# Moving part of the one-hot key construction from the Vector engine to the Scalar engine

A Trainium2 kernel in raw Bass, reviewed for correctness before it was run.

## The reference

~~~python
import numpy as np
import jax
import jax.numpy as jnp
def _softmax(x, axis=-1):
    return jax.nn.softmax(x, axis=axis)
def _gelu(x):
    return jax.nn.gelu(x, approximate=True)
def _silu(x):
    return jax.nn.silu(x)
def _sigmoid(x):
    return jax.nn.sigmoid(x)
def _layernorm(x, axis=-1, eps=1e-05):
    m = jnp.mean(x, axis=axis, keepdims=True)
    v = jnp.var(x, axis=axis, keepdims=True)
    return (x - m) / jnp.sqrt(v + eps)
def _scatter_add(tgt, idx, src, axis=0):
    return tgt.at[idx].add(src)
def _segment_sum(src, seg, n):
    return jax.ops.segment_sum(src, seg, n)
kernel_name = 'mk_gnn_resnorm_d1_gnn_r8_f7e9a5'
def setup_inputs(seed: int=0):
    np.random.seed(seed)
    _w = jnp.asarray
    def _rec_inputs():
        import jax
        import jax.numpy as jnp
        _gk = jax.random.key(seed)
        x = -0.000202 + 1 * jax.random.normal(jax.random.fold_in(_gk, 1), (12500, 64), jnp.float32)
        src = jax.random.randint(jax.random.fold_in(_gk, 2), (400000,), 0, 12500, jnp.int32)
        dst = jax.random.randint(jax.random.fold_in(_gk, 3), (400000,), 0, 12500, jnp.int32)
        _o = jnp.argsort(dst, stable=True)
        src = src[_o]
        dst = dst[_o]
        edge_attr_64 = -8.16379e-05 + 0.999858 * jax.random.normal(jax.random.fold_in(_gk, 12), (400000, 64), jnp.float32)
        edge_weight1 = jax.random.uniform(jax.random.fold_in(_gk, 13), (400000, 1), jnp.float32, 0.0, 0.999999)
        return (x, src, dst, edge_attr_64, edge_weight1)
    x, src, dst, edge_attr_64, edge_weight1 = _rec_inputs()
    def _L0_gnn_setup():
        import jax, jax.numpy as jnp
        import numpy as np
        N_SRC = 12500
        N_DST = 12500
        N_EDGES = 200000
        HID = 64
        key = jax.random.key(seed)
        ks = jax.random.split(key, 7)
        feat_src = jax.random.normal(ks[0], (N_SRC, HID), dtype=jnp.float32)
        review_feat = jax.random.normal(ks[1], (N_EDGES, HID), dtype=jnp.float32)
        edge_w = jax.random.uniform(ks[2], (N_EDGES, 1), dtype=jnp.float32)
        bound = float(np.sqrt(6.0 / (HID + HID)))
        node_w = jax.random.uniform(ks[3], (HID, HID), dtype=jnp.float32, minval=-bound, maxval=bound)
        review_w = jax.random.uniform(ks[4], (HID, HID), dtype=jnp.float32, minval=-bound, maxval=bound)
        src_idx = jax.random.randint(ks[5], (N_EDGES,), 0, N_SRC, dtype=jnp.int32)
        dst_idx = jax.random.randint(ks[6], (N_EDGES,), 0, N_DST, dtype=jnp.int32)
        return {'feat_src': feat_src, 'review_feat': review_feat, 'edge_w': edge_w, 'node_w': node_w, 'review_w': review_w, 'src_idx': src_idx, 'dst_idx': dst_idx}
    _L0_gnn_all = _L0_gnn_setup()
    _L0_gnn_in = {k: v for k, v in _L0_gnn_all.items() if k in ('node_w', 'review_w')}
    del _L0_gnn_all
    return {'x': x, 'src': src, 'dst': dst, 'edge_attr_64': edge_attr_64, 'edge_weight1': edge_weight1, 'L0_gnn_node_w': _L0_gnn_in['node_w'], 'L0_gnn_review_w': _L0_gnn_in['review_w']}
def reference(x, src, dst, edge_attr_64, edge_weight1, L0_gnn_node_w, L0_gnn_review_w):
    import jax
    import jax.numpy as jnp
    def _L0_gnn_ref(feat_src, review_feat, edge_w, node_w, review_w, src_idx, dst_idx):
        import jax, jax.numpy as jnp
        import numpy as np
        N_SRC = 12500
        N_DST = 12500
        N_EDGES = 200000
        HID = 64
        h = feat_src @ node_w.T
        rf = review_feat @ review_w.T
        m = (h[src_idx] + rf) * edge_w
        return jax.ops.segment_sum(m, dst_idx, num_segments=N_DST)
    x = _layernorm(x + _L0_gnn_ref(x, edge_attr_64, edge_weight1, L0_gnn_node_w, L0_gnn_review_w, src, dst), axis=-1)
    return x
_drawn_inputs = setup_inputs
def setup_inputs(seed=0):
    import zlib
    import numpy as np
    out = dict(_drawn_inputs(seed))
    spreads = {}
    factors = {}
    for name, (base, spread) in spreads.items():
        noise = np.random.default_rng([zlib.crc32(name.encode()), seed]).standard_normal(out[name].shape)
        drawn = base * np.exp(spread * noise) if base else spread * noise
        out[name] = jnp.asarray(drawn.astype(out[name].dtype))
    for name, factor in factors.items():
        out[name] = (out[name] * factor).astype(out[name].dtype)
    return out
~~~

## The kernel before

This version passed the check below.

Parts that the change does not touch are left out, as marked.

~~~python
from collections import namedtuple
from contextlib import ExitStack
import concourse.bass as bass
from concourse import mybir
ALU = mybir.AluOpType
ACT = mybir.ActivationFunctionType
F32 = mybir.dt.float32
F16 = mybir.dt.float16
BF16 = mybir.dt.bfloat16
F32R = mybir.dt.float32r
I32 = mybir.dt.int32
I16 = mybir.dt.int16
U32 = mybir.dt.uint32
AX_X = mybir.AxisListType.X
P = 128
LO_BITS = 7
TILES = 25
CHUNK_SLOTS = 2
PARTS = 5
PART_BUFS = 3
WIN = 128
WIN_SHIFT = 7
W_HIGH = -(1 << 12)
SPAN = 7
UT = 16
PAD = 32
SUB = 8
FAR = -1000.0
LN_EPS = 1e-5
D = 3
GW = 21
RG = 6
ROUNDS = 20
GATHERED = 4
SUMMED = 6
SPILLS = 8
HOT_BUFS = 6
ATTR_BUFS = 2
NOWHERE = 1000.0
PORTIONS_AT = (4, 8, 12, 16, 20)
SUM_G, MULTIPLY_G, SUM_A, MULTIPLY_A, TURN = 4, 8, 12, 16, 8
def build(nc, x, src, dst, attr, weight, node_w, review_w, out):
    NODES, F = x.shape
    EDGES = src.shape[0]
    CHUNK = P * TILES
    ALL_CHUNKS = EDGES // CHUNK
    PER_PART = TILES // PARTS
    UNIT = UT * P
    HI = (NODES - 1) // P + 1
    QUADS = P // PAD
    STACK = UT // QUADS
    KEYS = HI * D
    NS = GW * D
    EVACS = GW // 2 + 1
    RW = RG * GW
    FIRST_NODE = NODES - ROUNDS * RW * D
    G_UNITS = ROUNDS * GATHERED
    FROM = G_UNITS * UNIT
    A_UNITS = (EDGES - FROM - 1) // UNIT + 1
    A_FROM = EDGES - A_UNITS * UNIT
    A_EXTRA = (FROM - A_FROM) // P
    SAMPLES = A_UNITS * UT
    ROW0 = A_FROM // P
    G_LANES, A_LANES = GATHERED * UT, SUMMED * UT
    LANES = max(G_LANES, A_LANES)
    BATCH = max(GATHERED, SUMMED)
    LAST_A = A_UNITS - (ROUNDS - 1) * SUMMED
    CELLS = 4
    SPILL_NS = SPILLS * D
    assert STACK * SUB == PAD and SPAN <= SUB
    assert EDGES == ALL_CHUNKS * CHUNK and 2 * F == P and EDGES % P == 0
    assert TILES == PARTS * PER_PART and WIN == 1 << WIN_SHIFT and P == 1 << LO_BITS
    assert GW % 2 == 1 and RG % 2 == 0 and RW % HOT_BUFS == 0 and RW <= P and CELLS * RW <= 512
    assert ROUNDS % 2 == 0 and ROUNDS >= 4 and KEYS % 2 == 0 and KEYS <= 512
    assert 0 < LAST_A <= SUMMED and G_UNITS <= P and A_UNITS <= P and SAMPLES % 4 == 0 and SAMPLES // 4 <= 512
    assert 0 <= A_EXTRA < UT and FIRST_NODE >= 0 and SPILLS % 2 == 0 and SPILLS <= GW
    MAX_WINDOWS = (NODES - 1) // WIN + 1
    ALL_WINDOWS = MAX_WINDOWS * ALL_CHUNKS
    J = 8
    edges = [*range(0, HI, J), HI]
    blocks = [(h, until - h) for h, until in zip(edges, edges[1:])]
    BLOCKS = len(blocks)
    ACT_BLOCKS = BLOCKS // 2 + 1
    BY_P = NODES // P
    with ExitStack() as ctx:
        def sb(name, shape, dt=F32):
            return ctx.enter_context(nc.sbuf_tensor(name, shape, dt))
        def ps(name, shape, dt=F32):
            return ctx.enter_context(nc.psum_tensor(name, shape, dt))
        def sem(name):
            return ctx.enter_context(nc.semaphore(name))
# ... lines 92 to 110 left out
        quad_of = sb("quad_of", [LANES, P])
        all_ones = sb("all_ones", [P, P])
        part_i = sb("part_i", [P, 2], I32)
        part_f = sb("part_f", [P, 3])
# ... lines 115 to 122 left out
        a_slot_hot = sb("a_slot_hot", [P, WIN])
        g_slots = sb("g_slots", [P, 2 * F])
        a_slots = sb("a_slots", [P, F])
        sample_tab = sb("sample_tab", [P, SAMPLES], I16)
        compared = sb("compared", [RW, SAMPLES], BF16)
        b_all = sb("b_all", [RW, ROUNDS])
        bias_all = sb("bias_all", [RW, ROUNDS])
        start_all = sb("start_all", [RW, ROUNDS])
        over_all = sb("over_all", [RW, ROUNDS])
        less = sb("less", [RW, 4])
        row_i = sb("row_i", [RW, 1], I32)
        run_i = sb("run_i", [RW, 1], I32)
        dst_row = sb("dst_row", [RW, P], I32)
        run_src = sb("run_src", [RW, P], I32)
        run_dst = sb("run_dst", [RW, P], I32)
        run_w = sb("run_w", [RW, P])
        off = sb("off", [RW, P])
        off2 = sb("off2", [RW, P])
        KEY, LO, W_LOW, W_TOP = range(CELLS)
        packed = sb("packed", [P, CELLS, P])
        cols = [sb(f"cols{b}", [P, CELLS, RW]) for b in range(2)]
        hot_key = [sb(f"hot_key{b}", [P, KEYS], F32R) for b in range(HOT_BUFS)]
        hot_lo = [sb(f"hot_lo{b}", [P, 2, P], F32R) for b in range(HOT_BUFS)]
        tri = sb("tri", [RW, RW])
        rank = sb("rank", [RW, 2, ROUNDS])
        chosen = sb("chosen", [RW, SPILLS, ROUNDS])
        taken = sb("taken", [RW, SPILLS, ROUNDS])
        spill_of = sb("spill_of", [RW, 2, SPILLS])
        lane_bad = sb("lane_bad", [RW, 1])
        spill_b = sb("spill_b", [SPILLS, 2])
        spill_i = sb("spill_i", [SPILLS, 1], I32)
        spill_tab = sb("spill_tab", [1, SPILLS], I32)
        bad_tab = sb("bad_tab", [1, 4])
        column = sb("column", [P, WIN])
        count16 = sb("count16", [P, KEYS], F16)
        ident = sb("ident", [P, P])
        eps = sb("eps", [P, 1])
        g_tab = sb("g_tab", [1, G_UNITS], I32)
        a_tab = sb("a_tab", [1, A_UNITS], I32)
        flag_tab = sb("flag_tab", [1, 1], I32)
        ok_tab = sb("ok_tab", [1, 1], I32)
        w_t = sb("w_t", [2 * F, 2 * F])
        w_mean = sb("w_mean", [2 * F, 1])
        x_total = packed[:, 0, 0:HI]
        room = counts[:, :, :, :].rearrange("p b h n -> p (b h n)")
        ROOM = 2 * HI * NS
        def part(at, np_, shape, dt=F32):
# ... lines 170 to 172 left out
            flat = room[0:np_, at:at + size]
            flat = flat.bitcast(dt) if dt != F32 else flat
            return at + size, flat.rearrange("p (a b) -> p a b", a=shape[0])
        at, u_dst = part(0, G_UNITS, [UT, P], I32)
        at, u_lo_hi = part(at, G_UNITS, [2, UT])
# ... lines 178 to 256 left out
        run_ready = sem("run_ready")
        runs_landed = sem("runs_landed")
        prep_step = sem("prep_step")
        prepared = sem("prepared")
        turned = sem("turned")
        cols_ready = sem("cols_ready")
        gathered = [sem(f"gathered{s}") for s in range(GATHERED)]
        g_attr_landed = [sem(f"g_attr_landed{s}") for s in range(ATTR_BUFS)]
        a_attr_landed = [sem(f"a_attr_landed{s}") for s in range(ATTR_BUFS)]
        g_hot_made = sem("g_hot_made")
        a_hot_made = sem("a_hot_made")
        g_slot_hot_made = sem("g_slot_hot_made")
        a_slot_hot_made = sem("a_slot_hot_made")
        g_summed = sem("g_summed")
        a_summed = sem("a_summed")
        g_copied = sem("g_copied")
        a_copied = sem("a_copied")
        g_multiplied = sem("g_multiplied")
        a_multiplied = sem("a_multiplied")
        added = sem("added")
        hot_ready = sem("hot_ready")
        counted = sem("counted")
        counts_read = sem("counts_read")
        x_summed = sem("x_summed")
        x_added = sem("x_added")
        spill_step = sem("spill_step")
        spill_totals = sem("spill_totals")
        spill_ranked = sem("spill_ranked")
        spill_chosen = sem("spill_chosen")
        spill_found = sem("spill_found")
        spill_ready = sem("spill_ready")
        spill_landed = sem("spill_landed")
        spill_checked = sem("spill_checked")
        spill_bad = sem("spill_bad")
        ok_ready = sem("ok_ready")
        gathers_begun = sem("gathers_begun")
        general_go = sem("general_go")
        general_done = sem("general_done")
        chunk_dst_loaded = sem("chunk_dst_loaded")
        chunk_cols = sem("chunk_cols")
        chunk_turned = sem("chunk_turned")
        chunk_tables = sem("chunk_tables")
        src_landed = [sem(f"src_landed{s}") for s in range(CHUNK_SLOTS)]
# ... lines 300 to 320 left out
        def by_partition(dram, c):
            return dram[bass.ds(c * CHUNK, CHUNK)].rearrange("(p k) -> p k", k=TILES)
        weights = weight.rearrange("e a -> (e a)")
        def is_narrow(eng):
            return eng.value_load(flag_tab[0:1, 0:1], min_val=0, max_val=1)
        def is_ok(eng):
            eng.wait_ge(ok_ready, 1)
            return eng.value_load(ok_tab[0:1, 0:1], min_val=0, max_val=1)
        Round = namedtuple("Round", "r p")
        def first(at, g):
            return at.r * RW + g * GW
        def evacs_before(at, g):
            return at.r * (RG * EVACS) + g * EVACS
        def group_no(at, g):
            return at.r * RG + g
        def windows_of(at, g):
            return SPILLS if isinstance(at.r, int) and at.r == ROUNDS - 1 and g == RG else GW
        def a_units(at):
            return LAST_A if isinstance(at.r, int) and at.r == ROUNDS - 1 else SUMMED
        PER_ROUND = GATHERED + SUMMED + 2 * RG
        BEGUN_ADDS = 3
# ... lines 342 to 447 left out
        def _(pool):
# ... lines 449 to 462 left out
            def gather_row(q):
# ... lines 464 to 468 left out
                ).then_inc(row_landed, 16)
            def gather_runs_to(tiles, index, landed):
                for tile, dram in zip(tiles, (src, dst, weights)):
                    pool.indirect_dma_start(
# ... lines 473 to 561 left out
        def _(dve):
# ... lines 563 to 591 left out
            def take_src(q, p):
                dve.wait_ge(g_read, q + 1)
                dve.tensor_copy(g_src_cols[p][:, :], g_turn_ps[:, 0:G_LANES]).then_inc(src_ready, 1)
            def make_hot_of(hot_tile, cols_tile, i, made, n):
                hot = hot_tile[:, :, 0:QUADS * PAD].rearrange("p q (j c) -> p q j c", j=QUADS)[:, :, :, 0:SPAN]
                shape = [P, STACK, QUADS, SPAN]
                rel, w = (cols_tile[:, n_, i * UT:(i + 1) * UT].rearrange("p (q j) -> p q j", q=STACK)
                          .unsqueeze(3).to_broadcast(shape) for n_ in range(2))
                number = column[:, 0:SPAN].unsqueeze(1).unsqueeze(1).to_broadcast(shape)
                dve.tensor_tensor(hot, number, rel, ALU.is_equal).then_inc(made, 1)
                dve.wait_ge(made, n * 2 + 1)
                dve.tensor_tensor(hot, hot, w, ALU.mult).then_inc(made, 1)
            def make_g_hot(at, i):
                u = at.r * GATHERED + i
# ... lines 606 to 630 left out
            def add_a(at, i):
                u = at.r * SUMMED + i
                base = dve.value_load(a_tab[0:1, bass.ds(u, 1)], min_val=0, max_val=NODES - 1)
                dve.wait_ge(added, adds_before(at, i) + (1 if i < GATHERED else 0))
                dve.wait_ge(a_multiplied, u + 2)
                dve.tensor_tensor(sums[F:2 * F, bass.ds(base, WIN)], sums[F:2 * F, bass.ds(base, WIN)], a_window_ps,
                                  ALU.add).then_inc(added, 1)
            def add_x(at, g):
# ... lines 639 to 641 left out
                for half in range(2):
                    dve.wait_ge(added, before + half)
                    made = dve.tensor_tensor(to, to, x_ps[half * F:(half + 1) * F, 0:NS], ALU.add)
                    made.then_inc(added, 1)
            def add_spills():
                before = adds_before(Round(ROUNDS - 1, 1), RG)
                dve.wait_ge(x_summed, ROUNDS * RG + 2)
                for s in range(SPILLS):
                    node = dve.value_load(spill_tab[0:1, s:s + 1], min_val=0, max_val=NODES - 1)
                    to = sums[0:F, bass.ds(node, D)]
                    for half in range(2):
                        dve.wait_ge(added, before + 2 * s + half)
                        dve.tensor_tensor(to, to, x_ps[half * F:(half + 1) * F, s * D:(s + 1) * D], ALU.add
                                          ).then_inc(added, 1)
                dve.wait_ge(added, before + 2 * SPILLS)
            def find_rows(q):
                half = 0.5 * SAMPLES - 1.0 + ROW0
# ... lines 659 to 673 left out
            def prepare_runs(n, b, before):
# ... lines 675 to 677 left out
                dve.tensor_scalar(t, dst_i, b, 1.0, ALU.subtract, ALU.subtract)
                dve.tensor_scalar(pack_i[:, KEY, :], src_i, LO_BITS, None, ALU.arith_shift_right)
                dve.tensor_scalar(pack_i[:, LO, :], src_i, P - 1, None, ALU.bitwise_and)
                dve.tensor_scalar(pack_i[:, W_TOP, :], w_i.bitcast(I32), W_HIGH, None, ALU.bitwise_and
# ... lines 682 to 685 left out
                dve.tensor_tensor(pack[:, W_LOW, :], w_i, pack[:, W_TOP, :], ALU.subtract)
                dve.scalar_tensor_tensor(pack[:, KEY, :], pack_i[:, KEY, :], float(D), t, ALU.mult, ALU.add
                                         ).then_inc(prep_step, 1)
                dve.wait_ge(prep_step, before + 2)
                dve.tensor_scalar(far, far, 1.5, NOWHERE, ALU.is_gt, ALU.mult).then_inc(prep_step, 1)
                dve.wait_ge(prep_step, before + 4)
                dve.scalar_tensor_tensor(pack[:, KEY, :], pack[:, KEY, :], 1.0, far, ALU.add, ALU.add
                                         ).then_inc(prepared, 1)
            def prepare(q):
                dve.wait_ge(runs_landed, (q + 1) * 48)
                if not isinstance(q, int) or q >= 1:
                    dve.wait_ge(turned, q)
                over = over_all[:, bass.ds(q, 1)]
                prepare_runs(RW, b_all[:, bass.ds(q, 1)], q * 5)
                dve.tensor_scalar(over, off[:, P - 1:P], 1.5, None, ALU.is_lt).then_inc(prep_step, 1)
                dve.wait_ge(prep_step, q * 5 + 5)
                dve.scalar_tensor_tensor(over, start_all[:, bass.ds(q, 1)], float(EDGES - P), over,
                                         ALU.is_lt, ALU.mult)
            def make_hot(at, g, k):
                h, j = (g * GW + k) % HOT_BUFS, (g % RG) * GW + k
                cols_ = cols[at.p if g < RG else 1 - at.p]
                n = first(at, g) + k
                if k == 0 and g % RG == 0:
                    dve.wait_ge(cols_ready, at.r + g // RG + 1)
                if not isinstance(n, int) or n >= HOT_BUFS:
                    dve.wait_ge(counted, n - HOT_BUFS + 1)
                dve.tensor_scalar(hot_key[h][:, :], count16[:, :], cols_[:, KEY, j:j + 1], None, ALU.is_equal)
                dve.scalar_tensor_tensor(
                    hot_lo[h][:, :, :], count16[:, 0:P].unsqueeze(1).to_broadcast([P, 2, P]), cols_[:, LO, j:j + 1],
                    cols_[:, W_LOW:W_TOP + 1, j].unsqueeze(2).to_broadcast([P, 2, P]), ALU.is_equal, ALU.mult
                ).then_inc(hot_ready, 1)
            spill_steps = 0
            def spill_did(ins):
                nonlocal spill_steps
                spill_steps += 1
                ins.then_inc(spill_step, 1)
                dve.wait_ge(spill_step, spill_steps)
            def total_spills():
                spill_did(dve.tensor_scalar(chosen[:, 0, :], start_all[:, :], float(EDGES - 2 * P), None, ALU.is_gt))
                dve.tensor_tensor_scan(rank[:, 0, :], all_ones[0:RW, 0:ROUNDS], over_all[:, :], 0.0, ALU.mult, ALU.add)
                spill_did(dve.tensor_tensor(chosen[:, 0, :], chosen[:, 0, :], over_all[:, :], ALU.mult))
                dve.tensor_reduce(lane_bad[:, :], chosen[:, 0, :], AX_X, ALU.add)
                dve.tensor_tensor(rank[:, 1, :], rank[:, 0, :], over_all[:, :], ALU.subtract).then_inc(spill_totals, 1)
            def choose_spills():
                dve.wait_ge(spill_ranked, 1)
                shape = [RW, SPILLS, ROUNDS]
                spill_did(dve.tensor_scalar(rank[:, 1, :], rank[:, 1, :], turn_ps[0:RW, 0:1], None, ALU.add))
                dve.tensor_scalar(bad_tab[:, 0:1], turn_ps[0:1, 1:2], float(SPILLS), None, ALU.is_gt)
                spill_did(dve.tensor_tensor(chosen[:, :, :], rank[:, 1, :].unsqueeze(1).to_broadcast(shape),
                                            column[0:RW, 0:SPILLS].unsqueeze(2).to_broadcast(shape), ALU.is_equal))
                spill_did(dve.tensor_tensor(chosen[:, :, :], chosen[:, :, :],
                                            over_all[:, :].unsqueeze(1).to_broadcast(shape), ALU.mult))
# ... lines 738 to 747 left out
            def find_spills():
                dve.wait_ge(spill_found, 1)
                dve.tensor_scalar(spill_b[:, 0:1], turn_ps[0:SPILLS, 1:2], -NOWHERE, None, ALU.add)
                dve.tensor_scalar(spill_tab[:, :], turn_ps[0:1, 2:2 + SPILLS], -NOWHERE, 0.0, ALU.add, ALU.max)
                dve.tensor_scalar(bad_tab[:, 1:2], turn_ps[0:1, 2 + SPILLS:3 + SPILLS], 0.0, None, ALU.is_gt)
                dve.tensor_scalar(spill_i[:, :], turn_ps[0:SPILLS, 0:1], float(P), float(EDGES - P), ALU.add, ALU.min
                                  ).then_inc(spill_ready, 1)
            def prepare_spills():
                dve.wait_ge(spill_landed, 48)
                prepare_runs(SPILLS, spill_b[:, 0:1], ROUNDS * 5)
                dve.tensor_scalar(spill_b[:, 1:2], off[0:SPILLS, P - 1:P], 1.5, None, ALU.is_lt).then_inc(spill_checked, 1)
            def judge_spills():
                dve.wait_ge(spill_bad, 1)
                spill_did(dve.tensor_scalar(bad_tab[:, 2:3], turn_ps[0:1, 0:1], 1.0, None, ALU.mult))
                spill_did(dve.tensor_reduce(bad_tab[:, 3:4], bad_tab[:, 0:3], AX_X, ALU.add))
                dve.tensor_scalar(ok_tab[:, :], bad_tab[:, 3:4], 0.0, None, ALU.is_equal).then_inc(ok_ready, 1)
            def add_chunk(c, s, r, first=None):
                base = dve.value_load(base_tab[0:1, 0, bass.ds(c, 1)], min_val=0, max_val=NODES - 1)
                if first is None:
                    first = dve.value_load(window_tab[0:1, 0, bass.ds(c, 1)], min_val=0, max_val=ALL_WINDOWS)
                until = dve.value_load(window_tab[0:1, 0, bass.ds(c + 1, 1)], min_val=0, max_val=ALL_WINDOWS)
                dve.wait_ge(edge_landed[s], (r + 1) * 48)
                dve.wait_ge(left_ready, first + c + 1)
                dve.tensor_scalar(dst_left[:, 0, :], dst_sb[:, s, :], lo_all[:, 0, bass.ds(c, 1)], None, ALU.subtract
                                  ).then_inc(left_ready, 1)
                with dve.Fori(first, until) as w:
                    dve.wait_ge(left_ready, w + c + 2)
                    for q in range(PARTS):
                        if q >= PART_BUFS:
                            dve.wait_ge(part_used[q - PART_BUFS], w + 1)
                        for i in range(PER_PART):
                            k = q * PER_PART + i
                            made = dve.tensor_scalar(scatter[:, q % PART_BUFS, i * WIN:(i + 1) * WIN], column[:, :],
                                                     dst_left[:, 0, k:k + 1], w_sb[:, s, k:k + 1],
                                                     ALU.is_equal, ALU.mult)
                        made.then_inc(scatter_ready[q], 1)
                    dve.wait_ge(window_summed, w + 1)
                    dve.wait_ge(window_added, w + 1)
# ... lines 786 to 817 left out
            def total_nodes():
                dve.wait_ge(x_tab_loaded, 32 if NODES % P else 16)
                for h0, j in blocks:
                    made = dve.tensor_reduce(x_total[:, h0:h0 + j], x_tab[:, h0:h0 + j, :], AX_X, ALU.add)
                made.then_inc(totals_ready, 1)
                dve.wait_ge(totals_ready, 1)
            def centre(b):
# ... lines 825 to 914 left out
            step(dve.tensor_reduce(worst[:, 0, 3:4], worst[:, 0, 0:3], AX_X, ALU.max))
            dve.tensor_scalar(flag_tab[:, 0:1], worst[:, 0, 3:4], 0.0, None, ALU.is_equal).then_inc(tables_ready, 1)
            dve.wait_ge(w_turned, 1)
            step(dve.tensor_reduce(w_mean[:, :], w_t_ps[:, 0:F], AX_X, ALU.add))
            step(dve.tensor_scalar(w_mean[:, :], w_mean[:, :], 1.0 / F, None, ALU.mult))
            for a in range(2):
                made = dve.tensor_scalar(w_t[:, a * F:(a + 1) * F], w_t_ps[:, 0:F], w_mean[:, 0:1], None, ALU.subtract)
            made.then_inc(w_t_ready, 1)
            dve.wait_ge(tables_ready, 1)
            narrow = is_narrow(dve)
            with dve.If(narrow == 1):
# ... lines 926 to 935 left out
                def step_of(at, g):
# ... lines 937 to 951 left out
                    for k in range(HOT_BUFS, GW + HOT_BUFS):
# ... lines 953 to 973 left out
                        if k == 24 and has_a:
                            add_a(at, g)
                            if later_a:
                                make_a_slot_hot(*next_unit(at, g, SUMMED))
                        if k < GW and k < windows_of(at, c):
                            make_hot(at, c, k)
                        elif k >= GW and not (last and c == RG):
                            make_hot(at, c + 1, k - GW)
                    add_x(at, g)
                def round_of(at):
                    for g in range(RG):
                        step_of(at, g)
                each_round(dve, round_of)
# ... lines 987 to 994 left out
                dve.memset(sums[:, :], 0.0).then_inc(general_go, 1)
                dve.wait_ge(general_go, 1)
                make_chunk_tables()
                until = each_chunk(dve, add_chunk)
                dve.wait_ge(window_added, until + 1)
                dve.sem_inc(general_done, 1)
            dve.sem_inc(sums_ready, 1)
            finish()
        @block.scalar
        def _(act):
            def read_g(q, p):
                act.wait_ge(g_turned, q + 1)
                act.activation(g_slot_dst[p][:, :], g_first_ps, ACT.Identity, bias=part_f[:, 1:2])
                act.activation(g_cols[p][:, :, :].rearrange("p n t -> p (n t)"), g_turn_ps[:, G_LANES:3 * G_LANES],
                               ACT.Copy).then_inc(g_read, 1)
            def read_a(q, p):
                act.wait_ge(a_turned, q + 1)
                act.activation(a_slot_dst[p][:, :], a_first_ps, ACT.Identity, bias=part_f[:, 1:2])
                act.activation(a_cols[p][:, :, :].rearrange("p n t -> p (n t)"), a_turn_ps, ACT.Copy).then_inc(a_read, 1)
            def read_cols(q, p, n=RW):
                act.wait_ge(turned, q + 1)
                act.activation(cols[p][:, :, 0:n], turn_ps[:, 0:CELLS * n].rearrange("p (q t) -> p q t", q=CELLS), ACT.Copy
                               ).then_inc(cols_ready, 1)
            def compare(q):
                if not isinstance(q, int) or q >= 1:
                    act.wait_ge(row_ready, q)
                act.activation(compared[:, :], sample_tab[0:RW, :], ACT.Sign, bias=bias_all[:, bass.ds(q, 1)],
                               accum_out=less[:, 0:1]).then_inc(compared_all, 1)
            def copy_g(at, i):
                u = at.r * GATHERED + i
                act.wait_ge(g_summed, u + 1 + GATHERED)
                act.wait_ge(g_multiplied, u + 1)
                act.activation(g_slots[:, :], g_slots_ps, ACT.Copy).then_inc(g_copied, 1)
            def copy_a(at, i):
                u = at.r * SUMMED + i
                act.wait_ge(a_summed, u + 1 + ATTR_BUFS)
                act.wait_ge(a_multiplied, u + 1)
                act.activation(a_slots[:, :], a_slots_ps, ACT.Copy).then_inc(a_copied, 1)
            def read_counts(at, g, e):
                n = min(2, windows_of(at, g) - 2 * e)
                act.wait_ge(counted, first(at, g) + (2 * e + n))
                no = group_no(at, g)
                if e == 0 and (not isinstance(no, int) or no >= 1):
                    act.wait_ge(x_summed, no)
                to = counts[:, g % 2, :, 2 * e * D:(2 * e + n) * D].rearrange("p h (a d) -> p a h d", d=D)
                act.activation(to, count_ps[(g + e) % 2][:, 0:n, 0:KEYS].rearrange("p a (h d) -> p a h d", d=D), ACT.Copy
                               ).then_inc(counts_read, 1)
            act.wait_ge(consts_ready, 1)
            read_g(0, 0)
            act.wait_ge(samples_spread, 1)
            for h in range(2):
                last = act.activation(sample_tab[:, h * (SAMPLES // 2):(h + 1) * (SAMPLES // 2)]
                                      .rearrange("p (a s) -> p a s", a=2),
                                      count_ps[h][:, :, 0:SAMPLES // 4], ACT.Copy)
            last.then_inc(samples_read, 1)
            act.wait_ge(samples_read, 1)
            compare(0)
            read_a(0, 0)
            act.wait_ge(u_dst_loaded, 16)
            act.dma_start(x_tab[:, 0:BY_P, :], x[0:BY_P * P, :].rearrange("(h l) f -> l h f", l=P)
                          ).then_inc(x_tab_loaded, 16)
            if BY_P < HI:
                act.dma_start(x_tab[0:NODES - BY_P * P, BY_P, :], x[BY_P * P:NODES, :]).then_inc(x_tab_loaded, 16)
            act.wait_ge(tables_ready, 1)
            with act.If(is_narrow(act) == 1):
                read_cols(0, 0)
                for e in range(EVACS):
                    read_counts(Round(0, 0), 0, e)
                def step_of(at, g):
                    last = is_last(at)
                    c = g + 1
                    evacs = (windows_of(at, c) + 1) // 2
                    for e in range(EVACS):
                        if e < evacs:
                            read_counts(at, c, e)
                        if e == 1 and g < GATHERED:
                            copy_g(at, g)
                        if e == 2 and g == 0 and not last:
                            compare(at.r + 1)
                        if e == 3:
                            if g == 1 and not last:
                                read_g(at.r + 1, 1 - at.p)
                            if g == 2 and not last:
                                read_a(at.r + 1, 1 - at.p)
                            if g == 4 and not last:
                                read_cols(at.r + 1, 1 - at.p)
                            if g == 3 and last:
                                read_cols(at.r + 1, 1 - at.p, SPILLS)
                        if e == 5 and g < a_units(at):
                            copy_a(at, g)
                def round_of(at):
                    for g in range(RG):
                        step_of(at, g)
                each_round(act, round_of)
            for n, (h0, j) in enumerate(blocks):
                act.wait_ge(out_added, n + 1)
                if n >= 2:
                    act.wait_ge(var_ready, n - 1)
                act.activation(square[:, n % 2, 0:j, :], x_tab[:, h0:h0 + j, :], ACT.Square).then_inc(squared, 1)
                act.wait_ge(var_ready, n + 1)
                act.activation(std[:, h0:h0 + j], var[:, h0:h0 + j], ACT.Sqrt, bias=eps[:, :], scale=1.0 / F
                               ).then_inc(std_ready, 1)
            for n, (h0, j) in enumerate(blocks[0:ACT_BLOCKS]):
                act.wait_ge(rstd_ready, n + 1)
                for h in range(h0, h0 + j):
                    last = act.activation(x_tab[:, h, :], x_tab[:, h, :], ACT.Copy, scale=rstd[:, h:h + 1])
                last.then_inc(act_scaled, 1)
        @block.tensor
        def _(pe):
            def turn_g(q):
                pe.wait_ge(g_prepared, q + 1)
                if not isinstance(q, int) or q >= 1:
                    pe.wait_ge(cols_ready, q)
                n = G_LANES
                pe.matmul(g_first_ps, quad_of[0:n, :], g_first_at[:, 0, :], start=True, stop=False)
                pe.matmul(g_first_ps, all_ones[0:n, :], g_first_at[:, 1, :], start=False, stop=True)
                for k, from_ in enumerate((g_src, g_rel, g_stage_w)):
                    done = pe.transpose(g_turn_ps[:, k * n:(k + 1) * n], from_[:, :], ident[0:n, 0:n])
                done.then_inc(g_turned, 1)
            def turn_a(q):
                pe.wait_ge(a_prepared, q + 1)
                pe.wait_ge(g_read, q + 1)
                pe.wait_ge(src_ready, q + 1)
                n = A_LANES if not isinstance(q, int) or q < ROUNDS - 1 else LAST_A * UT
                pe.matmul(a_first_ps, quad_of[0:n, :], a_first_at[0:n, 0, :], start=True, stop=False)
                pe.matmul(a_first_ps, all_ones[0:n, :], a_first_at[0:n, 1, :], start=False, stop=True)
                for k, from_ in enumerate((a_rel, a_stage_w)):
                    done = pe.transpose(a_turn_ps[:, k * A_LANES:k * A_LANES + n], from_[0:n, :], ident[0:n, 0:n])
# ... lines 1123 to 1130 left out
            def sum_rows(to, hot_tile, tiles):
                hot = hot_tile[:, :, :].rearrange("p q c -> p (q c)")
                for q in range(STACK):
                    for j in range(QUADS):
                        at = (q * QUADS + j) * PAD
                        done = pe.matmul(to[j * PAD:(j + 1) * PAD, :], hot[:, at:at + PAD], tiles[:, q * QUADS + j, :],
                                         start=(q == 0), stop=(q == STACK - 1))
                return done
            def sum_g(at, i):
                u, s = at.r * GATHERED + i, (at.p * GATHERED + i) % ATTR_BUFS
# ... lines 1141 to 1159 left out
            def multiply_a(at, i):
                u = at.r * SUMMED + i
                pe.wait_ge(a_copied, u + 2)
                pe.wait_ge(a_slot_hot_made, u + 1)
                pe.wait_ge(added, adds_before(at, i) + (1 if i < GATHERED else -2))
                pe.matmul(a_window_ps, a_slots[:, :], a_slot_hot[:, :], start=True, stop=True).then_inc(a_multiplied, 1)
            def sum_chunk(c, s, r, first=None):
                if first is None:
                    first = pe.value_load(window_tab[0:1, 0, bass.ds(c, 1)], min_val=0, max_val=ALL_WINDOWS)
                until = pe.value_load(window_tab[0:1, 0, bass.ds(c + 1, 1)], min_val=0, max_val=ALL_WINDOWS)
                with pe.Fori(first, until) as w:
                    pe.wait_ge(edge_landed[s], (r + 1) * 48)
                    pe.wait_ge(window_added, w + 1)
                    for k in range(TILES):
                        if k % PER_PART == 0:
                            pe.wait_ge(scatter_ready[k // PER_PART], w + 1)
                            pe.wait_ge(chunk_gathered[s][k // PER_PART], (r + 1) * (16 * PER_PART))
                        q, i = divmod(k, PER_PART)
                        done = pe.matmul(window_ps[:, 0:WIN], chunk_rows[:, s, k, :],
                                         scatter[:, q % PART_BUFS, i * WIN:(i + 1) * WIN],
                                         start=(k == 0), stop=(k == TILES - 1))
                        if i == PER_PART - 1 and q < PARTS - PART_BUFS:
                            done.then_inc(part_used[q], 1)
                    done.then_inc(window_summed, 1)
                return until
            def count_window(at, g, k):
                n, h = first(at, g) + k, (g * GW + k) % HOT_BUFS
                e = k // 2
                pe.wait_ge(hot_ready, n + 1)
                if k % 2 == 0:
                    before = evacs_before(at, g) + e
                    if not isinstance(before, int) or before >= 2:
                        pe.wait_ge(counts_read, before - 1)
                for i in range(2):
                    done = pe.matmul(count_ps[(g + e) % 2][:, k % 2, 0:KEYS], hot_lo[h][:, i, :], hot_key[h][:, :],
                                     start=(i == 0), stop=(i == 1))
                done.then_inc(counted, 1)
            def sum_x(at, g, pieces, n=NS):
                for hi in pieces:
                    if hi == 0:
                        no = group_no(at, g)
                        pe.wait_ge(counts_read, evacs_before(at, g) + (windows_of(at, g) + 1) // 2)
                        if not isinstance(no, int) or no >= 1:
                            pe.wait_ge(added, adds_before(at, g))
                    half = hi % 2
                    done = pe.matmul(x_ps[half * F:(half + 1) * F, 0:n], x_tab[:, hi, :], counts[:, g % 2, hi, 0:n],
                                     start=(hi < 2), stop=(hi >= HI - 2))
                    if hi == HI - 1:
                        done.then_inc(x_summed, 1)
            def multiply_out():
                pe.wait_ge(sums_ready, 1)
# ... lines 1211 to 1226 left out
            for n in range(4):
                done = pe.matmul(count_ps[n // 2][:, n % 2, 0:SAMPLES // 4], all_ones[0:A_UNITS, :],
                                 a_diag[:, n * (UT // 4):(n + 1) * (UT // 4), :].rearrange("p t u -> p (t u)"),
                                 start=True, stop=True)
# ... lines 1231 to 1246 left out
            with pe.If(is_narrow(pe) == 1):
                for k in range(GW):
                    count_window(Round(0, 0), 0, k)
                pe.wait_ge(x_tab_loaded, 32 if NODES % P else 16)
                def step_of(at, g):
                    last = is_last(at)
# ... lines 1253 to 1304 left out
            with pe.Else():
                pe.wait_ge(x_tab_loaded, 32 if NODES % P else 16)
            with pe.If(is_ok(pe) == 0):
                pe.wait_ge(chunk_cols, 1)
# ... lines 1309 to 1316 left out
INPUTS = ["x", "src", "dst", "edge_attr_64", "edge_weight1", "L0_gnn_node_w", "L0_gnn_review_w"]
def kernel(**inputs):
# ... lines 1319 to 1323 left out
    for name in INPUTS:
        a = np.ascontiguousarray(inputs[name])
        arrays[name] = a
        args.append(nc.dram_tensor(name, a.shape, mybir.dt.from_np(a.dtype), kind="ExternalInput").ap())
    out = nc.dram_tensor("out", arrays["x"].shape, F32, kind="ExternalOutput").ap()
# ... lines 1329 to 1332 left out
~~~

## The change

For five of the 21 windows in each group, the one-hot key tile `hot_key` is now built by ScalarE instead of VectorE, which takes work off the busier engine. ScalarE keeps a negated copy of the key columns in `neg_key`. It forms the distance |column − key| in `far_key` and turns that into 1 or 0 with Relu(1 − distance). `act_key_ready` tells TensorE when such a tile is complete, and `far_made` orders the two ScalarE steps.

~~~diff
--- before.py
+++ after.py
@@ -34,8 +34,9 @@
 GATHERED = 4
 SUMMED = 6
 SPILLS = 8
 HOT_BUFS = 6
+ACT_KEYS = (1, 5, 9, 13, 17)
 ATTR_BUFS = 2
 NOWHERE = 1000.0
 PORTIONS_AT = (4, 8, 12, 16, 20)
 SUM_G, MULTIPLY_G, SUM_A, MULTIPLY_A, TURN = 4, 8, 12, 16, 8
@@ -140,8 +141,10 @@
         off2 = sb("off2", [RW, P])
         KEY, LO, W_LOW, W_TOP = range(CELLS)
         packed = sb("packed", [P, CELLS, P])
         cols = [sb(f"cols{b}", [P, CELLS, RW]) for b in range(2)]
+        neg_key = [sb(f"neg_key{b}", [P, RW]) for b in range(2)]
+        far_key = sb("far_key", [P, KEYS], F16)
         hot_key = [sb(f"hot_key{b}", [P, KEYS], F32R) for b in range(HOT_BUFS)]
         hot_lo = [sb(f"hot_lo{b}", [P, 2, P], F32R) for b in range(HOT_BUFS)]
         tri = sb("tri", [RW, RW])
         rank = sb("rank", [RW, 2, ROUNDS])
@@ -274,8 +277,10 @@
         g_multiplied = sem("g_multiplied")
         a_multiplied = sem("a_multiplied")
         added = sem("added")
         hot_ready = sem("hot_ready")
+        far_made = sem("far_made")
+        act_key_ready = sem("act_key_ready")
         counted = sem("counted")
         counts_read = sem("counts_read")
         x_summed = sem("x_summed")
         x_added = sem("x_added")
@@ -708,9 +713,10 @@
                 if k == 0 and g % RG == 0:
                     dve.wait_ge(cols_ready, at.r + g // RG + 1)
                 if not isinstance(n, int) or n >= HOT_BUFS:
                     dve.wait_ge(counted, n - HOT_BUFS + 1)
-                dve.tensor_scalar(hot_key[h][:, :], count16[:, :], cols_[:, KEY, j:j + 1], None, ALU.is_equal)
+                if k not in ACT_KEYS:
+                    dve.tensor_scalar(hot_key[h][:, :], count16[:, :], cols_[:, KEY, j:j + 1], None, ALU.is_equal)
                 dve.scalar_tensor_tensor(
                     hot_lo[h][:, :, :], count16[:, 0:P].unsqueeze(1).to_broadcast([P, 2, P]), cols_[:, LO, j:j + 1],
                     cols_[:, W_LOW:W_TOP + 1, j].unsqueeze(2).to_broadcast([P, 2, P]), ALU.is_equal, ALU.mult
                 ).then_inc(hot_ready, 1)
@@ -1012,10 +1018,31 @@
                 act.activation(a_slot_dst[p][:, :], a_first_ps, ACT.Identity, bias=part_f[:, 1:2])
                 act.activation(a_cols[p][:, :, :].rearrange("p n t -> p (n t)"), a_turn_ps, ACT.Copy).then_inc(a_read, 1)
             def read_cols(q, p, n=RW):
                 act.wait_ge(turned, q + 1)
+                act.activation(neg_key[p][:, 0:n], turn_ps[:, KEY * n:(KEY + 1) * n], ACT.Copy, scale=-1.0)
                 act.activation(cols[p][:, :, 0:n], turn_ps[:, 0:CELLS * n].rearrange("p (q t) -> p q t", q=CELLS), ACT.Copy
                                ).then_inc(cols_ready, 1)
+            def keys_before(at, g, k):
+                return (at.r * RG + g) * len(ACT_KEYS) + sum(i < k for i in ACT_KEYS)
+            def make_key(at, g, k):
+                h, j = (g * GW + k) % HOT_BUFS, (g % RG) * GW + k
+                n, made = first(at, g) + k, keys_before(at, g, k)
+                neg = neg_key[at.p if g < RG else 1 - at.p]
+                if not isinstance(n, int) or n >= HOT_BUFS:
+                    act.wait_ge(counted, n - HOT_BUFS + 1)
+                act.activation(far_key[:, :], count16[:, :], ACT.Abs, bias=neg[:, j:j + 1]).then_inc(far_made, 1)
+                act.wait_ge(far_made, made + 1)
+                act.activation(hot_key[h][:, :], far_key[:, :], ACT.Relu, bias=all_ones[:, 0:1], scale=-1.0
+                               ).then_inc(act_key_ready, 1)
+            def keys_after(at, g, e):
+                for ahead in (2 * e + HOT_BUFS, 2 * e + HOT_BUFS + 1):
+                    at_g, at_k = g + ahead // GW, ahead % GW
+                    over = isinstance(at.r, int) and at.r * RG + at_g > ROUNDS * RG
+                    if e == EVACS - 1 and ahead > 2 * e + HOT_BUFS:
+                        continue
+                    if at_k in ACT_KEYS and not over and at_k < windows_of(at, at_g):
+                        make_key(at, at_g, at_k)
             def compare(q):
                 if not isinstance(q, int) or q >= 1:
                     act.wait_ge(row_ready, q)
                 act.activation(compared[:, :], sample_tab[0:RW, :], ACT.Sign, bias=bias_all[:, bass.ds(q, 1)],
@@ -1057,17 +1084,27 @@
                 act.dma_start(x_tab[0:NODES - BY_P * P, BY_P, :], x[BY_P * P:NODES, :]).then_inc(x_tab_loaded, 16)
             act.wait_ge(tables_ready, 1)
             with act.If(is_narrow(act) == 1):
                 read_cols(0, 0)
+                for w in ACT_KEYS:
+                    if w < HOT_BUFS:
+                        make_key(Round(0, 0), 0, w)
                 for e in range(EVACS):
                     read_counts(Round(0, 0), 0, e)
+                    keys_after(Round(0, 0), 0, e)
                 def step_of(at, g):
                     last = is_last(at)
                     c = g + 1
                     evacs = (windows_of(at, c) + 1) // 2
                     for e in range(EVACS):
                         if e < evacs:
                             read_counts(at, c, e)
+                            if not (last and c == RG):
+                                keys_after(at, c, e)
+                            else:
+                                for ahead in (2 * e + HOT_BUFS, 2 * e + HOT_BUFS + 1):
+                                    if ahead in ACT_KEYS and ahead < SPILLS:
+                                        make_key(at, c, ahead)
                         if e == 1 and g < GATHERED:
                             copy_g(at, g)
                         if e == 2 and g == 0 and not last:
                             compare(at.r + 1)
@@ -1185,8 +1222,10 @@
             def count_window(at, g, k):
                 n, h = first(at, g) + k, (g * GW + k) % HOT_BUFS
                 e = k // 2
                 pe.wait_ge(hot_ready, n + 1)
+                if k in ACT_KEYS:
+                    pe.wait_ge(act_key_ready, (at.r * RG + g) * len(ACT_KEYS) + ACT_KEYS.index(k) + 1)
                 if k % 2 == 0:
                     before = evacs_before(at, g) + e
                     if not isinstance(before, int) or before >= 2:
                         pe.wait_ge(counts_read, before - 1)
~~~

## The check

The check is the build for the chip, then a run in the instruction-level simulator with its race detector on. The run must end, and the outputs must be finite and agree with the reference within bounds. The ways it can end:

A. it passes
B. a data race: two accesses to the same memory (SBUF, PSUM or DRAM) that nothing orders, a PSUM bank conflict among them
C. a semaphore race: a wait that different increments can meet, or an increment or clear that is not ordered with a wait and can change what the wait sees
D. deadlock or hang: instructions wait on each other for ever, whether the build finds the cycle, the simulator stops, or the run times out
E. NaN or inf turns up in an output or on the way
F. wrong values: finite, but they differ from the reference by more than the check allows
G. a read of memory that was never written or still holds another tile's data, or an access out of bounds
H. the build refuses the kernel: no space, an operand or instruction that the hardware rules do not allow, or a check of the builder such as low-precision accumulation
I. the chip stops the program with an error

## The review, before the run

**Values.** `count16` holds small integers and keys are integers in fp32, so `Abs` with bias −key gives 0 on a match and at least 1 otherwise. Far keys reach roughly 15000, which fits fp16, and rounding there cannot bring a distance below 1. `Relu` with scale −1 and bias 1 then gives exactly 1 or 0, as `is_equal` did. `KEY` is 0, so `turn_ps[:, KEY * n:(KEY + 1) * n]` is the key block for both n=126 and n=8.

**Counts.** `keys_after` covers `ahead` 6..26. That is k=9, 13, 17 of the group and k=1, 5 of the next, each once and in order. `keys_before` agrees with the TensorE wait `(at.r * RG + g) * len(ACT_KEYS) + ACT_KEYS.index(k) + 1`. The 120 full groups give 600 increments. The spill group adds k=1 and 5, made at g=4 of the last round (e=8 and e=10), so 602. The last branch (`ahead < SPILLS`) sees only 6 and 7 below 8, neither of them an `ACT_KEYS` entry, and adds nothing.

**`hot_key` reuse.** `make_key` waits `counted >= n - HOT_BUFS + 1`, so the slot's previous window has been multiplied. Whichever engine filled it earlier is ordered through `hot_ready` or `act_key_ready`, then TensorE, then `counted`. TensorE waits on both semaphores before reading. Safe.

**Deadlock.** `read_counts` at e already waits for window 2e+1, or for window 20 at e=10. The `counted` wait in `make_key` is therefore already met. Keys are made about six windows ahead; key 9, for example, follows evacuation 1, while window 8 already needs evacuation 2. No cycle found.

**PSUM.** Both reads of `turn_ps` follow `turned`, and the second increments `cols_ready`, which covers the first.

**Constants.** `all_ones` and `count16` should be covered by `consts_ready` and `tables_ready`.

**Space and registers.** About 1.6 KB per partition and two semaphores are added. The full allocation is not visible.

**`neg_key`, later rounds.** `read_cols` for the next round runs at g=4, e=3; its first reader is `make_key(at, 6, 1)` at e=8. Between them, at e=5, `make_key(at, 5, 17)` waits on `far_made` for an `Abs` issued after the `neg_key` write. That wait covers the write.

**`neg_key`, first round.** ScalarE runs `read_cols(0, 0)` and then at once `make_key(Round(0, 0), 0, 1)`. The first instruction writes `neg_key[0]` without an increment, and the second writes `cols[0]` and increments `cols_ready`. The next is `act.activation(far_key[:, :], count16[:, :], ACT.Abs, bias=neg[:, j:j + 1])`, which reads `neg_key[0][:, 1:2]`.

Here n=1 is below `HOT_BUFS`, so the `counted` wait is skipped. ScalarE never waits on `cols_ready`, and `far_made` is waited on only after this read. Nothing orders the write and the read except program order.

Program order is not enough by this kernel's own discipline. `act.wait_ge(samples_read, 1)` separates ScalarE's write of `sample_tab` from its own read in `compare(0)`. `far_made` does the same for `far_key`. The Trainium skill's VectorE page reports stale [P,1] operands on a same-engine read-after-write with no semaphore, including a ScalarE accumulator output used as the next op's scale. It also says one intervening VectorE op removed the effect. The `cols` copy is such an intervening op here, but a detector that tracks semaphores gives it no credit.

**`far_key`.** It is a single buffer. The `Abs` for k=5 overwrites it right after the `Relu` for k=1 reads it, and no wait on `act_key_ready` stands between. This is an in-order write-after-read, milder, but also unordered by any semaphore.

The least trusted place is the hand-over of `neg_key` from `read_cols(0, 0)` to the first `make_key`. A ScalarE wait on `cols_ready` before it would close it.

Chances: A 24, B 65, C 2, D 2, E 1, F 2, G 1, H 3, I 0.

Forecast: B

## The result

The version failed with a data race.

~~~text
RaceCondition: Single-core race (core 0)
READ(neg_key0) without proper synchronization with prior op WRITE(neg_key0) which is Activation instruction #10, but this READ is only synchronized with Activation instructions through #7.
Prior Instruction I-6157 : ACT Activation wait:S[turned]>=1 out=[dt.float32@neg_key0_set:[[126, 128], [1, 126]]] in=[dt.float32@turn_ps_set:[[512, 128], [1, 126]], 0, -1, 0] func=ActivationFunctionType.Copy 
Current Instruction I-6159 : ACT Activation out=[dt.float16@far_key_set:[[294, 128], [1, 294]]] in=[dt.float16@count16_set:[[294, 128], [1, 294]], dt.float32@neg_key0_set+1:[[126, 128], [1, 1]], 1, 0] func=ActivationFunctionType.Abs  update:S[far_made]++1
~~~

## The repair

A later version passed the same check. Against the failing version:

~~~diff
--- before.py
+++ after.py
@@ -1022,20 +1022,24 @@
                 act.activation(neg_key[p][:, 0:n], turn_ps[:, KEY * n:(KEY + 1) * n], ACT.Copy, scale=-1.0)
                 act.activation(cols[p][:, :, 0:n], turn_ps[:, 0:CELLS * n].rearrange("p (q t) -> p q t", q=CELLS), ACT.Copy
                                ).then_inc(cols_ready, 1)
             def keys_before(at, g, k):
                 return (at.r * RG + g) * len(ACT_KEYS) + sum(i < k for i in ACT_KEYS)
             def make_key(at, g, k):
                 h, j = (g * GW + k) % HOT_BUFS, (g % RG) * GW + k
                 n, made = first(at, g) + k, keys_before(at, g, k)
                 neg = neg_key[at.p if g < RG else 1 - at.p]
+                if g % RG == 0 and k == ACT_KEYS[0]:
+                    act.wait_ge(cols_ready, at.r + g // RG + 1)
                 if not isinstance(n, int) or n >= HOT_BUFS:
                     act.wait_ge(counted, n - HOT_BUFS + 1)
+                if not isinstance(made, int) or made >= 1:
+                    act.wait_ge(act_key_ready, made)
                 act.activation(far_key[:, :], count16[:, :], ACT.Abs, bias=neg[:, j:j + 1]).then_inc(far_made, 1)
                 act.wait_ge(far_made, made + 1)
                 act.activation(hot_key[h][:, :], far_key[:, :], ACT.Relu, bias=all_ones[:, 0:1], scale=-1.0
                                ).then_inc(act_key_ready, 1)
             def keys_after(at, g, e):
                 for ahead in (2 * e + HOT_BUFS, 2 * e + HOT_BUFS + 1):
                     at_g, at_k = g + ahead // GW, ahead % GW
                     over = isinstance(at.r, int) and at.r * RG + at_g > ROUNDS * RG
                     if e == EVACS - 1 and ahead > 2 * e + HOT_BUFS:
~~~

## Why

**Fault.** The change adds a write to the front of `read_cols` that carries no increment of its own:

`act.activation(neg_key[p][:, 0:n], turn_ps[:, KEY * n:(KEY + 1) * n], ACT.Copy, scale=-1.0)`

The `cols` copy after it increments `cols_ready`. In the narrow branch ScalarE runs `read_cols(0, 0)` and then `make_key(Round(0, 0), 0, w)` for w = 1 and 5.

For the first call, n = first(at, 0) + 1 = 1. That is below `HOT_BUFS` = 6, so `act.wait_ge(counted, n - HOT_BUFS + 1)` is not emitted. The next instruction is the `Abs` with `bias=neg[:, j:j + 1]`, where j = 1. The wait on `far_made` comes only after it.

**The message.** The prior instruction I-6157 waits `S[turned]>=1`, which is q + 1 for q = 0, and writes 126 columns of `neg_key0`. The current instruction I-6159 carries no wait. Its bias operand is `neg_key0_set+1`, the column j = 1, and it updates `far_made`. In code order only the `cols` copy stands between the two.

ScalarE's last wait was the one on `turned`, before the write. So the detector credits the read with "Activation instructions through #7", while the write is #10. For this read the detector gave program order on one engine no credit.

**Why only this hand-over.** The call for w = 5 comes after the wait on `far_made` for w = 1. The `Abs` it waits for follows the `neg_key` write.

In a later round, `read_cols` runs at g = 4, e = 3 (g = 3 in the last round). The first reader is the k = 1 key of group 6, made at g = 4, e = 8. Between them, at g = 4, e = 5, the k = 17 key of group 5 is made, and its `far_made` wait covers the write.

**Repair.** The line that removes the reported race is `act.wait_ge(cols_ready, at.r + g // RG + 1)`, under `g % RG == 0 and k == ACT_KEYS[0]`. For round 0 it waits for 1, the increment of the `cols` copy issued just after the `neg_key` write. For g = 6 it waits for at.r + 2, which `read_cols(at.r + 1, …)` supplies earlier in ScalarE's own stream, so it cannot deadlock.

The wait names an increment on a later instruction of the same in-order queue. `read_g` already marks its two writes in that way. It is a real wait in the program, which holds the read until that later copy has completed, so it does not merely silence the check. After round 0 it repeats an order that `far_made` already gave.

The second addition, `act.wait_ge(act_key_ready, made)`, has nothing to do with the printed message. It makes each `Abs` wait until the previous `Relu` has read the single `far_key` buffer. `made` counts exactly the keys made before, so its value is right.

**Not settled.** The run stopped at the first race. No run shows whether the detector would have objected to the overwrite of `far_key`, so whether the `cols_ready` wait alone would pass is not run. The lines that would tie #7 to a particular semaphore are only partly shown.

## On a chip

Harm is possible but not shown: a stale `neg_key` column would give a wrong `hot_key` for window 1 and so wrong counts. The Trainium skill's VectorE page measures stale [P,1] operands on trn2 without a semaphore, including a ScalarE accumulator output used as the next op's `scale`, but it also reports that one intervening VectorE op removed the effect. Here the 504-column `cols` copy intervenes on ScalarE, a case that is not measured, so the program has no guarantee and the chip may well give right values.

## The review in hindsight

The review was right in letter, place and cause. The deciding step was to split the first round from the later ones. For round 0 it worked out that "n=1 is below `HOT_BUFS`, so the `counted` wait is skipped", that "ScalarE never waits on `cols_ready`", and that `far_made` is waited on only after the read. The message shows exactly this: the read of `neg_key0_set+1` has no wait.

It also refused to let the intervening `cols` copy close the question, saying that a semaphore-tracking detector "gives it no credit". The kernel's own `act.wait_ge(samples_read, 1)` before `compare(0)` supported that reading. The wait it proposed on `cols_ready` is the one in the repair.

It also named the unordered reuse of `far_key`, which the repair orders too. Calling that one "milder" was a guess, and no run tests it. The line on `all_ones` and `count16` ("should be covered") rested on no quoted wait, but the repair passed without touching either.

## What to carry to other kernels

When a step moves to another engine, list each new buffer that the engine both writes and reads itself, and find a semaphore wait or an explicit drain between the write and the first read; being in order on one engine did not satisfy the race detector here. Trace the first trip separately, because waits guarded by a condition such as `n >= HOT_BUFS` are absent there, and a wait that orders every later trip by accident may not exist yet. The Trainium skill's VectorE page gives the hardware reason: with no semaphore between two consecutive VectorE ops, a [P,1] operand that the first wrote was read stale in every trial, and the tail of a larger tile was stale too.
